# Reordering of the Strassen A-side sums, of the down-weight splitting, and of the final step's product additions

A Trainium2 kernel in raw Bass, reviewed for correctness before it was run.

## The reference

~~~python
import numpy as np
import jax
import jax.numpy as jnp
def _softmax(x, axis=-1):
    return jax.nn.softmax(x, axis=axis)
def _gelu(x):
    return jax.nn.gelu(x, approximate=True)
def _silu(x):
    return jax.nn.silu(x)
def _sigmoid(x):
    return jax.nn.sigmoid(x)
def _layernorm(x, axis=-1, eps=1e-05):
    m = jnp.mean(x, axis=axis, keepdims=True)
    v = jnp.var(x, axis=axis, keepdims=True)
    return (x - m) / jnp.sqrt(v + eps)
def _scatter_add(tgt, idx, src, axis=0):
    return tgt.at[idx].add(src)
def _segment_sum(src, seg, n):
    return jax.ops.segment_sum(src, seg, n)
kernel_name = 'mk_recurrent_d1_jaxref_r2_9564ea'
def setup_inputs(seed: int=0):
    np.random.seed(seed)
    _w = jnp.asarray
    def _L0_attn_setup():
        import jax, jax.numpy as jnp
        import numpy as np
        D_MODEL = 1024
        N_HEADS = 16
        HEAD_DIM = D_MODEL // N_HEADS
        SCALE = HEAD_DIM ** (-0.5)
        key = jax.random.key(seed)
        ks = jax.random.split(key, 9)
        B, L, D = (4, 2048, D_MODEL)
        s = 1.0 / np.sqrt(D)
        inp = {'x': jax.random.normal(ks[0], (B, L, D), dtype=jnp.float32)}
        inp['Wq'] = jax.random.normal(ks[1], (D, D), dtype=jnp.float32) * s
        inp['bq'] = jnp.zeros((D,), dtype=jnp.float32)
        inp['Wk'] = jax.random.normal(ks[2], (D, D), dtype=jnp.float32) * s
        inp['bk'] = jnp.zeros((D,), dtype=jnp.float32)
        inp['Wv'] = jax.random.normal(ks[3], (D, D), dtype=jnp.float32) * s
        inp['bv'] = jnp.zeros((D,), dtype=jnp.float32)
        inp['Wo'] = jax.random.normal(ks[4], (D, D), dtype=jnp.float32) * s
        inp['bo'] = jnp.zeros((D,), dtype=jnp.float32)
        return inp
    _L0_attn_in = _L0_attn_setup()
    def _L0_ffn_setup():
        import jax, jax.numpy as jnp
        import numpy as np
        E = 8
        K = 2
        CAP = 256
        H = 1024
        F = 4096
        key = jax.random.key(seed)
        ks = jax.random.split(key, 6)
        inp = {'hidden_states': jax.random.normal(ks[0], (2, 512, H), jnp.float32), 'router_w': jax.random.normal(ks[1], (E, H), jnp.float32) * (0.01 / np.sqrt(H)), 'w1': jax.random.normal(ks[2], (F, H), jnp.float32) * (1.0 / np.sqrt(H)), 'b1': jax.random.normal(ks[3], (F,), jnp.float32) * 0.01, 'w2': jax.random.normal(ks[4], (H, F), jnp.float32) * (1.0 / np.sqrt(F)), 'b2': jax.random.normal(ks[5], (H,), jnp.float32) * 0.01}
        return inp
    _L0_ffn_in = _L0_ffn_setup()
    _d = {'L0_attn_x': _L0_attn_in['x'], 'L0_attn_Wq': _L0_attn_in['Wq'], 'L0_attn_bq': _L0_attn_in['bq'], 'L0_attn_Wk': _L0_attn_in['Wk'], 'L0_attn_bk': _L0_attn_in['bk'], 'L0_attn_Wv': _L0_attn_in['Wv'], 'L0_attn_bv': _L0_attn_in['bv'], 'L0_attn_Wo': _L0_attn_in['Wo'], 'L0_attn_bo': _L0_attn_in['bo'], 'L0_ffn_router_w': _L0_ffn_in['router_w'], 'L0_ffn_w1': _L0_ffn_in['w1'], 'L0_ffn_b1': _L0_ffn_in['b1'], 'L0_ffn_w2': _L0_ffn_in['w2'], 'L0_ffn_b2': _L0_ffn_in['b2']}
    _x0 = _d['L0_attn_x']
    _d['L0_attn_x'] = jax.random.normal(jax.random.fold_in(jax.random.key(seed), 1), (4, 1024, 1024), dtype=_x0.dtype)
    del _x0
    return _d
def reference(L0_attn_x, L0_attn_Wq, L0_attn_bq, L0_attn_Wk, L0_attn_bk, L0_attn_Wv, L0_attn_bv, L0_attn_Wo, L0_attn_bo, L0_ffn_router_w, L0_ffn_w1, L0_ffn_b1, L0_ffn_w2, L0_ffn_b2):
    def _L0_attn_ref(x, Wq, bq, Wk, bk, Wv, bv, Wo, bo):
        import jax, jax.numpy as jnp
        import numpy as np
        D_MODEL = 1024
        N_HEADS = 16
        HEAD_DIM = D_MODEL // N_HEADS
        SCALE = HEAD_DIM ** (-0.5)
        B, L, D = x.shape
        H, Hd = (N_HEADS, HEAD_DIM)
        q = jnp.einsum('bld,ed->ble', x, Wq) + bq
        k = jnp.einsum('bld,ed->ble', x, Wk) + bk
        v = jnp.einsum('bld,ed->ble', x, Wv) + bv
        phi_q = jax.nn.elu(q) + 1.0
        phi_k = jax.nn.elu(k) + 1.0
        phi_q = phi_q.reshape(B, L, H, Hd)
        phi_k = phi_k.reshape(B, L, H, Hd)
        v = v.reshape(B, L, H, Hd)
        kv_sum = jnp.cumsum(phi_k * v, axis=1)
        context = (phi_q * kv_sum).reshape(B, L, D) * SCALE
        return jnp.einsum('bld,ed->ble', context, Wo) + bo
    def _L0_ffn_ref(hidden_states, router_w, w1, b1, w2, b2):
        import jax, jax.numpy as jnp
        import numpy as np
        E = 8
        K = 2
        CAP = 256
        H = 1024
        F = 4096
        orig_shape = hidden_states.shape
        x = hidden_states.reshape(-1, H)
        N = x.shape[0]
        logits = x @ router_w.T
        probs = jax.nn.softmax(logits, axis=-1)
        top_p, top_i = jax.lax.top_k(probs, K)
        expert_flat = top_i.T.reshape(-1)
        probs_flat = top_p.T.reshape(-1)
        token_idx = jnp.tile(jnp.arange(N), K)
        onehot = (expert_flat[:, None] == jnp.arange(E)[None, :]).astype(jnp.int32)
        pos = jnp.take_along_axis(jnp.cumsum(onehot, axis=0), expert_flat[:, None], axis=1)[:, 0] - 1
        keep = pos < CAP
        dest = expert_flat * CAP + pos
        dest_m = jnp.where(keep, dest, E * CAP)
        buf = jnp.zeros((E * CAP, H), x.dtype).at[dest_m].set(x[token_idx], mode='drop')
        h = jax.nn.gelu(buf @ w1.T + b1, approximate=False) @ w2.T + b2
        gathered = jnp.where(keep[:, None], h[jnp.where(keep, dest, 0)], 0.0) * probs_flat[:, None]
        out = jnp.zeros_like(x).at[token_idx].add(gathered)
        return out.reshape(orig_shape)
    x = L0_attn_x
    xn = _layernorm(x, axis=-1)
    s = _L0_attn_ref(xn, L0_attn_Wq, L0_attn_bq, L0_attn_Wk, L0_attn_bk, L0_attn_Wv, L0_attn_bv, L0_attn_Wo, L0_attn_bo)
    g = _silu(_L0_ffn_ref(xn, L0_ffn_router_w, L0_ffn_w1, L0_ffn_b1, L0_ffn_w2, L0_ffn_b2))
    x = x + s * g
    return x
_drawn_inputs = setup_inputs
def setup_inputs(seed=0):
    import zlib
    import numpy as np
    out = dict(_drawn_inputs(seed))
    spreads = {'L0_attn_bq': (0.0, 0.432),
     'L0_attn_bk': (0.0, 0.333),
     'L0_attn_bv': (0.0, 0.1),
     'L0_attn_bo': (0.0, 2.0)}
    factors = {'L0_ffn_b1': 8.0, 'L0_ffn_b2': 8.0}
    for name, (base, spread) in spreads.items():
        noise = np.random.default_rng([zlib.crc32(name.encode()), seed]).standard_normal(out[name].shape)
        drawn = base * np.exp(spread * noise) if base else spread * noise
        out[name] = jnp.asarray(drawn.astype(out[name].dtype))
    for name, factor in factors.items():
        out[name] = (out[name] * factor).astype(out[name].dtype)
    return out
~~~

## The kernel before

This version passed the check below.

Parts that the change does not touch are left out, as marked.

~~~python
from contextlib import ExitStack
import numpy as np
import concourse.bass as bass
from concourse import mybir
F32 = mybir.dt.float32
F16 = mybir.dt.float16
I32 = mybir.dt.int32
U32 = mybir.dt.uint32
ALU = mybir.AluOpType
ACT = mybir.ActivationFunctionType
AX = mybir.AxisListType
ds = bass.ds
P = 128
TOKENS, D, F = 4096, 1024, 4096
SEQ = 1024
EXPERTS, TOPK, CAPACITY = 8, 2, 256
HEAD_DIM = 64
SCALE = HEAD_DIM ** -0.5
EPS = 1e-5
TILES = TOKENS // P
TOKEN_BLOCKS = TOKENS // 512
SEQ_TILES = SEQ // P
CH = D // P
SLOTS = EXPERTS * CAPACITY
SLOT_TILES = SLOTS // P
BLOCK = 512
BLOCKS = SLOTS // BLOCK
WIDE = SLOTS + P
NO_ROW = 8192
GF = 512
ATT_GROUPS, FFN_GROUPS = D // GF, F // GF
GROUPS = ATT_GROUPS + FFN_GROUPS
HALVES = 2
STEPS = HALVES * GROUPS
QUADS = 2 * STEPS
PAIRS = 4
HALF_TILES = SLOT_TILES // HALVES
XS, WS, KVS = 2.0 ** 5, 2.0 ** 8, 2.0 ** 4
WM, CS, HS = 2.0 ** 6, 1.0, 2.0 ** 2
HI, LO = 0, 1
PASSES = ((HI, HI), (HI, LO), (LO, HI))
UP = (1, 2, 6, 7, 5, 4, 3)
DOWN = (2, 1, 6, 5, 3, 7, 4)
A_OF = {1: "11", 2: "12", 3: "S4", 4: "22", 5: "S1", 6: "S2", 7: "S3"}
B_OF = {1: "11", 2: "21", 3: "22", 4: "T4", 5: "T1", 6: "T2", 7: "T3"}
A_NAMES = ("11", "12", "S2", "S1", "S4", "S3", "22")
UP_A = [A_OF[p] for p in UP]
DOWN_A = [A_OF[p] for p in DOWN]
C11, C12, C21, C22 = range(4)
DOWN_INTO = (C11, C11, C21, C22, C12, C22, C21)
DOWN_STARTS = (True, True, False, False, False, True, False)
# ... lines 52 to 64 left out
def build(nc, x, x_t, w_kv, router, w_up, w_down, b_k, b_v, b_q, b_o, b_1, b_2, out):
    kvs_dram = nc.dram_tensor("kvs_dram", (CH, P, WIDE), F32, kind="Internal").ap()
    s_dram = nc.dram_tensor("s_dram", (SLOT_TILES, P, D), F32, kind="Internal").ap()
    meta_dram = nc.dram_tensor("meta_dram", (SLOTS, 2), I32, kind="Internal").ap()
    xop_dram = nc.dram_tensor("xop_dram", (7, P, 2, 4, BLOCK), F16, kind="Internal").ap()
    xraw_dram = nc.dram_tensor("xraw_dram", (2, P, 2, 4, 2 * BLOCK), F16, kind="Internal").ap()
    up_dram = nc.dram_tensor("up_dram", (2 * GROUPS, 7, P, 2, BLOCK), F16, kind="Internal").ap()
    up_sums = nc.dram_tensor("up_sums", (2 * GROUPS, P, 4, BLOCK), F32, kind="Internal").ap()
    down_sums = nc.dram_tensor("down_sums", (GROUPS, P, 4, 2 * BLOCK), F32, kind="Internal").ap()
    down_dram = nc.dram_tensor("down_dram", (GROUPS, 7, P, 2, 2, BLOCK), F16, kind="Internal").ap()
    x_tiles = x.rearrange("(t p) d -> t p d", p=P)
    win_dram = kvs_dram.rearrange("c p s -> p c s")
    with ExitStack() as ctx:
        def sb(name, shape, dt):
            return ctx.enter_context(nc.sbuf_tensor(name, shape, dt))
        def sem(name):
            return ctx.enter_context(nc.semaphore(name))
# ... lines 82 to 97 left out
        US, DS = 4, 3
# ... lines 99 to 108 left out
        HOLE = BLOCK // 2
        KQ = 3
# ... lines 111 to 117 left out
        X_AT = {"11": (0, 0), "21": (4, 0), "22": (4, BLOCK), "T3": (0, 3 * BLOCK), "T1": (0, 2 * BLOCK),
                "T2": (4, 2 * BLOCK), "T4": (4, 3 * BLOCK)}
        X_NAMES = list(X_AT)
# ... lines 121 to 127 left out
        UP_AT = {"11": 0, "12": 1, "22": 2, "S1": 0, "S4": 1, "S2": 2, "S3": 3}
        DOWN_AT = {"11": 0, "22": 2, "21": 3, "T2": 0, "T3": 1, "T1": 2, "T4": 3}
        UNITS = [("up", k, c) for k in range(3) for c in range(2)]
# ... lines 131 to 138 left out
        G_STAGE = {"11": 0, "12": 1, "S4": 1, "22": 2, "21": 3, "S3": 3, "S2": 4, "S1": 5}
# ... lines 140 to 149 left out
        WL = 9
# ... lines 151 to 171 left out
        EARLY, SOON = TOKEN_BLOCKS - 2, TOKEN_BLOCKS + 1
# ... lines 173 to 211 left out
        bank = [ctx.enter_context(nc.psum_tensor(f"pair{i}", [P, 2 * BLOCK], F32)) for i in range(4)]
# ... lines 213 to 253 left out
        phi_ready, ctx_ready = sem("phi_ready"), sem("ctx_ready")
        g_sum, g_hi, g_lo = sem("g_sum"), sem("g_hi"), sem("g_lo")
        down_done, down_added = sem("down_done"), sem("down_added")
        row_loaded, s_stored = sem("row_loaded"), sem("s_stored")
        copied = sem("copied")
        gate_ready, fin_ready = sem("gate_ready"), sem("fin_ready")
        fs_loaded = [sem(f"fs_loaded{i}") for i in range(HALF_TILES)]
        fin_stored = [sem(f"fin_stored{i}") for i in range(PAIRS)]
        block = ctx.enter_context(nc.Block())
        INV_XW = 1.0 / (XS * WS)
        INV_XM = 1.0 / (XS * WM)
# ... lines 265 to 270 left out
        def made(k):
            return ("11", "22", "12", "S2", "S1", "S4", "S3") if in_line(k) else DOWN_A_ORDER
        DOWN_A_ORDER = tuple(DOWN_A)
        def made_count(k, name):
            return 7 * k + made(k).index(name) + 1
        def ended_before(k):
            return k - 1 if k % (2 * GROUPS) and (k % 2 == 0 or k % (2 * GROUPS) == 1) else None
# ... lines 278 to 286 left out
                return {3: (0,), 4: (1,), 5: (2,), 6: (3,)}
            return {3: (0,), 5: (1,)}
        def downs_in(k):
            if k == 0:
                return 0, (0, 1)
            if k % 2 and k < 2 * GROUPS:
                return (k - 1) // 2, {2 * GROUPS - 1: (4, 5, 6), 2 * GROUPS - 3: ()}.get(k, (2, 3))
            if k == 2 * GROUPS - 2:
                return k // 2 - 1, (2, 3, 4, 5, 6)
            return k // 2 - 1, (4, 5, 6) if 0 < k < 2 * GROUPS else ()
        def behind_adds(k):
            return {2 * FFN_GROUPS: (6,), 2 * GROUPS - 2: (5, 6), 2 * GROUPS - 1: (5, 6)}.get(k, ())
        VALUES = ("11", "22", "12", "21")
        LAST = STEPS - 1
        def last_at(j, t):
            return 14 * LAST + 14 * (t // 2) + 2 * j + t % 2
        LAST_TILES = (0, 1, 4, 5, 2, 3, 6, 7)
        def chain_bank(k):
            return out_bank(k % 2)
        def other_bank(k):
            return out_bank(1 - k % 2)
        P7_BANK, P4_BANK = out_bank(2), out_bank(3)
        DOWN_IN_CHAIN = (False, True, True, True, True, False, False)
        def down_banks(j, h):
            return bank[h if DOWN_IN_CHAIN[j] else 2 + h]
        def quad_before(n):
            return 2 * n + (1 if n % GROUPS == GROUPS - 1 else 2)
        def scores(u):
            return bank[2][0:EXPERTS + 1, u * BLOCK:(u + 1) * BLOCK]
        def by_token(u):
            n = (BLOCK // P) * (EXPERTS + 1)
            return bank[0][:, u * BLOCK:u * BLOCK + n].rearrange("p (t e) -> p t e", e=EXPERTS + 1)
        TRANSPOSED, KEPT = (bank[1], bank[3]), (bank[2], bank[3])
        def all_chunks(pair):
            return pair[:, :].rearrange("p (c t) -> p c t", c=CH)
        WKV_BEHIND = ((), (), (0,), (1, 2), (3, 4), (5, 6, 7, 8), (9, 10, 11), (12, 13, 14, 15))
# ... lines 323 to 328 left out
        def _(sp):
# ... lines 330 to 377 left out
            def load_up_op(a):
# ... lines 379 to 382 left out
                if name[0] == "S":
                    stored(sp, UNITS.index(("up", k, 1)) + 1)
                src = (up_sums if name[0] == "S" else w_up)[k, :, UP_AT[name], :]
                sp.dma_start(up_stage[a % US], src).then_inc(up_loaded[a % US], 16)
            def load_down_op(d):
# ... lines 388 to 391 left out
                if name[0] == "T":
                    stored(sp, UNITS.index(("down", n, 3)) + 1)
                src = (down_sums[n] if name[0] == "T" else w_down[n].rearrange("p (b c) n -> p b (c n)", b=4))
                sp.dma_start(down_stage[d % DS], src[:, DOWN_AT[name], :]).then_inc(down_loaded[d % DS], 16)
# ... lines 396 to 438 left out
            def save_x_sum(i, name):
                sp.wait_ge(xsum_lo, 16)
                sp.dma_start(xop_dram[X_NAMES.index(name)], t_stage[:, i]).then_inc(xsum_saved, 16)
            for d in range(DS):
                load_down_op(d)
# ... lines 444 to 459 left out
            for n in range(GROUPS - 1):
                for j in range(7):
                    save_up(2 * n + 3, (j,))
                    save_down(n + 1, downs_under(n).get(j, ()))
                if n == 0:
                    sp.wait_ge(down_added, 10)
                    load_row(b_o)
                if n == GROUPS - 3:
# ... lines 468 to 494 left out
            load_s(0, range(PAIRS))
            sp.wait_ge(down_added, 14 * (GROUPS - 1))
            load_row(b_2)
            for j in range(7):
# ... lines 499 to 518 left out
        def _(pool):
# ... lines 520 to 590 left out
            def save_s(n, sums):
                half = n // GROUPS
                for c, added in sums:
                    pool.wait_ge(down_added, 14 * n + added)
                    tile = HALF_TILES * half + PAIRS * (c // 2)
                    e = slice((c % 2) * BLOCK, (c % 2 + 1) * BLOCK)
                    pool.dma_start(s_dram[tile:tile + PAIRS, :, e].rearrange("t p e -> p t e"), acc[:, :, c, :])\
                      .then_inc(s_stored, 16)
            FIRST_SUMS, LAST_SUMS = ((C11, 4), (C12, 10)), ((C22, 12), (C21, 14))
# ... lines 600 to 616 left out
            def add_rows(half, i):
                st = HALF_TILES * half + i
                pool.wait_ge(fin_ready, HALF_TILES + LAST_TILES.index(i) + 1 if half else i + 1)
                pool.indirect_dma_start(
                    out, bass.IndirectOffsetOnAxis(ap=meta_s[:, st, 0:1].bitcast(U32), axis=0), fs(i, half), None,
                    bounds_check=TOKENS - 1, oob_is_err=False, compute_op=ALU.add).then_inc(fin_stored[i % PAIRS], 16)
            pool.wait_ge(meta_loaded, 16)
            pool.wait_ge(copied, 16 * 64)
            for i in range(PAIRS):
                add_rows(0, i)
            for i in range(PAIRS, HALF_TILES):
                pool.wait_ge(fin_stored[i - PAIRS], 16)
                pool.dma_start(fs(i, 0), s_dram[i]).then_inc(fs_loaded[i], 16)
            for i in range(PAIRS, HALF_TILES):
# ... lines 631 to 633 left out
            pool.wait_ge(s_stored, 128)
            for i in range(PAIRS, HALF_TILES):
                pool.dma_start(fs(i, 1), s_dram[HALF_TILES + i]).then_inc(fs_loaded[i], 16)
            for i in LAST_TILES:
                add_rows(1, i)
            for i in range(PAIRS):
                pool.wait_ge(fin_stored[i], 64)
        @block.scalar
        def _(act):
# ... lines 643 to 686 left out
            def tile(t, u, first=False):
                def exp_k(half):
# ... lines 689 to 692 left out
                    nc.scalar.activation(k_raw[:, e], k_raw[:, e], ACT.Relu).then_inc(kexp_ready, 1)
                if not first:
                    exp_k(0)
                at = act.value_load(start_i[0:1, ds(t + 2, 1)], min_val=0, max_val=SLOTS)
                for s in (0, 2):
                    act.wait_ge(stage_done, 5 * t + 4 + 1 + s + 1)
                    apart(act)
                    read_selected(copy, 1 - u, s, 2 + (u + 1 + s) % 2, ds(at, P), stage_act)
                    if s == 0 and not first:
                        exp_k(1)
                if first:
# ... lines 704 to 706 left out
                def high_x():
                    act.wait_ge(kx_ready, t + 3)
                    nc.scalar.activation(x_hl[u][:, HI, :], x_in[u], ACT.Copy, scale=XS).then_inc(kxhi_ready, 1)
                if not first:
                    high_x()
                for half in range(2):
# ... lines 713 to 735 left out
            def high_down(n, j):
                d = 7 * n + j
                act.wait_ge(down_loaded[d % DS], 16 * (d // DS + 1))
                if n:
                    act.wait_ge(down_done, 28 * (n - 1) + 4 * j + 4)
                    act.wait_ge(down_saved[j], 16 * n)
                elif j == 4:
                    stored(act, len(UNITS))
                nc.scalar.activation(down_ring[:, j, :, HI, :], down_stage[d % DS].rearrange("p (c n) -> p c n", c=2),
# ... lines 745 to 749 left out
            def keep_p1(k):
                if k:
                    act.wait_ge(quad_sum, 4 * (k - 1) + 3)
                keep_product(k, 0, copy_a, UP.index(1))
            def keep_p16(k):
                if k:
                    act.wait_ge(quad_sum, 4 * (k - 1) + 2)
                keep_product(k, 1, copy_b, UP.index(6))
            def keep_p165(k):
                act.wait_ge(quad_sum, 4 * k + 1)
                keep_product(k, 2, copy_a, UP.index(5))
            KVQS = [(k, i) for k in range(QUADS) if is_attention(k // 2) for i in range(4)]
            KVQ_HALF = len(KVQS) // HALVES
# ... lines 763 to 769 left out
            def value(k, i):
                name = VALUES[i]
                if name == "21":
                    act.wait_ge(up_done, 7 * k + UP.index(3) + 1)
                    if k:
                        act.wait_ge(g_lo, made_count(k - 1, "S3"))
                    src = chain_bank(k)
                else:
# ... lines 778 to 780 left out
                if is_attention(k // 2):
                    a = 4 * attention_quad(k) + i
                    to = ("S2", "S1")[i % 2]
                    if i < 2:
                        if k:
                            act.wait_ge(g_lo, made_count(k - 1, to))
                    else:
                        act.wait_ge(phi_ready, a - 1)
                    nc.scalar.activation(g_block(to), src, ACT.Exp, bias=bq_c[:, col:col + 1], scale=INV_XM)
                    nc.scalar.activation(g_block(name), src, ACT.Relu, bias=bq_c[:, col:col + 1], scale=INV_XM)\
                      .then_inc(hidden, 1)
                    ahead = a + KQ - 1
                    if a % KVQ_HALF and ahead // KVQ_HALF == a // KVQ_HALF:
                        load_kvq(ahead)
                else:
                    nc.scalar.activation(g_block(name), src, ACT.Gelu, bias=b1_c[:, col:col + 1], scale=INV_XM)\
                      .then_inc(hidden, 1)
            def high_g(k, name):
                n = k // 2
                if name[0] == "S":
                    act.wait_ge(g_sum, 4 * k + ("S3", "S2", "S4", "S1").index(name) + 1)
                elif is_attention(n):
                    act.wait_ge(ctx_ready, 4 * attention_quad(k) + VALUES.index(name) + 1)
                else:
                    act.wait_ge(hidden, 4 * k + VALUES.index(name) + 1)
                if n:
                    act.wait_ge(down_done, 28 * n if in_line(k) else 28 * (n - 1) + 4 * DOWN_A.index(name) + 4)
                nc.scalar.activation(g_ops[:, A_NAMES.index(name), k % 2, HI, :], g_block(name), ACT.Copy,
                                     scale=CS if is_attention(n) else HS).then_inc(g_hi, 1)
            def gate(half, i):
                act.wait_ge(meta_loaded, 16)
                act.wait_ge(fs_loaded[i], 16 * (half + 1))
                nc.scalar.activation(fs(i, half), fs(i, half), ACT.Silu,
                                     scale=meta_s[:, HALF_TILES * half + i, 1:2].bitcast(F32)).then_inc(gate_ready, 1)
            def gate_weights():
                act.wait_ge(scaled, 1)
# ... lines 817 to 832 left out
            def quad(k):
# ... lines 834 to 838 left out
                if finishing:
                    for i in range(PAIRS):
                        gate(0, i)
                    keep_p16(k)
                if e is not None:
                    for name in ("S2", "S1", "S4", "S3"):
                        high_g(e, name)
                if ups:
# ... lines 847 to 852 left out
                if ups:
                    high_up(k + 1, 1)
                if not before and not finishing:
                    keep_p16(k)
                if ups:
# ... lines 858 to 870 left out
                if in_line(k):
                    high_g(k, "22")
                for j in set(downs[-2:-1]) - set(behind_adds(k)):
                    high_down(m, j)
                value(k, 2)
# ... lines 876 to 879 left out
                if in_line(k):
                    high_g(k, "12")
                if not late:
                    value(k, 3)
                for j in set(downs[-1:]) - set(behind_adds(k)):
                    high_down(m, j)
                if ups:
                    high_up(k + 1, 6)
                if k == 2 * GROUPS + 2:
                    for i in range(PAIRS, HALF_TILES):
                        gate(0, i)
                if k % (2 * GROUPS) == 2 * FFN_GROUPS - 2:
# ... lines 892 to 895 left out
                    for a in range(KQ):
                        load_kvq(KVQ_HALF * half + a)
            def down(n):
                half = n // GROUPS
                last = n % GROUPS == GROUPS - 1
                k = 2 * n + 2
                ups = half == 0 and not last
                if last:
                    for i in behind_adds(2 * n + 1):
                        high_down(n, i)
                    high_g(2 * n + 1, "S2")
                    for name in ("S1", "S4", "S3"):
                        high_g(2 * n + 1, name)
                for j in range(7):
                    if not last:
                        for i in behind_adds(k)[j:j + 1]:
                            high_down(n, i)
                        high_g(k, DOWN_A[j])
                    if ups:
                        high_up(2 * n + 3, j)
                        for i in downs_under(n).get(j, ()):
                            high_down(n + 1, i)
            for half in range(HALVES):
                n0 = half * GROUPS
                quad(2 * n0)
                quad(2 * n0 + 1)
                for n in range(n0, n0 + GROUPS):
                    if n < n0 + GROUPS - 1:
                        quad(2 * n + 2)
                    down(n)
                    if n < n0 + GROUPS - 1:
# ... lines 927 to 930 left out
        def _(dve):
# ... lines 932 to 1102 left out
            def tile(t, u, g, first=False):
# ... lines 1104 to 1139 left out
                for half in range(2):
# ... lines 1141 to 1147 left out
                    nc.vector.tensor_tensor(v_raw[:, e[half]], v_raw[:, e[half]], k_exp[:, e[half]], ALU.mult)\
                      .then_inc(kv_ready, 1)
                    if half == 0 and not first:
                        read_odd(3)
                for half in range(2):
# ... lines 1153 to 1175 left out
            def low_up(k, j):
                a = 7 * k + j
                dve.wait_ge(up_hi, a + 1)
                nc.vector.scalar_tensor_tensor(up_ring(j)[:, LO, :], up_stage[a % US], WM, up_ring(j)[:, HI, :],
                                               ALU.mult, ALU.subtract).then_inc(up_w[j], 16)
            def low_down(n, j):
                d = 7 * n + j
                dve.wait_ge(down_hi, d + 1)
# ... lines 1184 to 1206 left out
            def c11(k):
                dve.wait_ge(up_done, 7 * k + UP.index(2) + 1)
                dve.wait_ge(copy_ready, 3 * k + 1)
                nc.vector.tensor_tensor(in_rows(g_block("11")), copy_a, in_rows(other_bank(k)), ALU.add).then_inc(quad_sum, 1)
            def p167(k):
                dve.wait_ge(up_done, 7 * k + UP.index(7) + 1)
                dve.wait_ge(copy_ready, 3 * k + 2)
                if k:
                    dve.wait_ge(g_lo, made_count(k - 1, "S4"))
                nc.vector.tensor_tensor(in_rows(g_block("12")), copy_b, in_rows(P7_BANK), ALU.add).then_inc(quad_sum, 1)
            def c22(k):
                dve.wait_ge(copy_ready, 3 * k + 3)
                nc.vector.tensor_tensor(in_rows(g_block("22")), copy_a, in_rows(P7_BANK), ALU.add).then_inc(quad_sum, 1)
            def c21(k):
                dve.wait_ge(up_done, 7 * k + UP.index(4) + 1)
                dve.wait_ge(quad_sum, 4 * k + 2)
                nc.vector.tensor_tensor(g_block("12"), g_block("12"), P4_BANK, ALU.add).then_inc(quad_sum, 1)
            def phi(k, i):
                v = g_block(VALUES[i])
                dve.wait_ge(hidden, 4 * k + i + 1)
                nc.vector.scalar_tensor_tensor(v, g_block(("S2", "S1")[i % 2]), 1.0, v, ALU.min, ALU.add).then_inc(phi_ready, 1)
            def times_sums(k, i):
                a = 4 * attention_quad(k) + i
                v = g_block(VALUES[i])
# ... lines 1231 to 1234 left out
            def context(k, i):
                if is_attention(k // 2):
                    phi(k, i)
                    times_sums(k, i)
            def value_ready(k, name):
                i = VALUES.index(name) + 1
                if is_attention(k // 2):
                    dve.wait_ge(ctx_ready, 4 * attention_quad(k) + i)
                else:
                    dve.wait_ge(hidden, 4 * k + i)
            def s3(k):
                value_ready(k, "21")
                nc.vector.tensor_tensor(g_block("S3"), g_block("11"), g_block("21"), ALU.subtract).then_inc(g_sum, 1)
            def s2(k):
                dve.wait_ge(g_sum, 4 * k + 1)
                nc.vector.tensor_tensor(g_block("S2"), g_block("22"), g_block("S3"), ALU.subtract).then_inc(g_sum, 1)
            def s4(k):
                dve.wait_ge(g_sum, 4 * k + 2)
                dve.wait_ge(g_lo, made_count(k, "12"))
                nc.vector.tensor_tensor(g_block("S4"), g_block("12"), g_block("S2"), ALU.subtract).then_inc(g_sum, 1)
            def s1(k):
                nc.vector.tensor_tensor(g_block("S1"), g_block("S2"), g_block("11"), ALU.add).then_inc(g_sum, 1)
            def low_g(k, name):
                dve.wait_ge(g_hi, made_count(k, name))
                to = g_ops[:, A_NAMES.index(name), k % 2, :, :]
                nc.vector.scalar_tensor_tensor(to[:, LO, :], g_block(name), CS if is_attention(k // 2) else HS,
                                               to[:, HI, :], ALU.mult, ALU.subtract).then_inc(g_lo, 1)
            def add_down(n, j, h):
                dve.wait_ge(down_done, 28 * n + 4 * j + 2 * h + 2)
                half, w, c = n // GROUPS, n % GROUPS, DOWN_INTO[j]
                to = acc[:, 2 * h:2 * h + 2, c, :]
                src = down_banks(j, h)[:, :].rearrange("p (t e) -> p t e", t=2)
                if w in (0, FFN_GROUPS) and j in (0, 2, 3, 4):
                    if w:
                        dve.wait_ge(s_stored, 64 * half + 64)
                    elif half == 0:
                        dve.wait_ge(xsum_saved, 64)
                    else:
                        dve.wait_ge(fin_ready, PAIRS if c < 2 else HALF_TILES)
                    dve.wait_ge(row_loaded, 32 * half + (32 if w else 16))
                    scale = 1.0 / ((CS if w else HS) * WM)
                    bias = b_row[:, (c % 2) * BLOCK:(c % 2 + 1) * BLOCK].unsqueeze(1).to_broadcast((P, 2, BLOCK))
                    ins = nc.vector.scalar_tensor_tensor(to, src, scale, bias, ALU.mult, ALU.add)
                else:
                    dve.wait_ge(down_added, 14 * n + 2 * j + h - 1)
                    scale = 1.0 / ((CS if is_attention(n) else HS) * WM)
                    ins = nc.vector.scalar_tensor_tensor(to, src, scale, to, ALU.mult, ALU.add)
                ins.then_inc(down_added, 1)
            def last_add(j, t):
                dve.wait_ge(down_done, 14 * LAST + last_at(j, t) + 1)
                dve.wait_ge(down_added, last_at(j, t) - 1 if j else 14 * LAST)
                to = acc[:, t, DOWN_INTO[j], :]
                nc.vector.scalar_tensor_tensor(to, down_banks(j, t // 2)[:, (t % 2) * BLOCK:(t % 2 + 1) * BLOCK], 1.0 / (CS * WM),
                                               to, ALU.mult, ALU.add).then_inc(down_added, 1)
            def result(half, i, part=None):
                if half:
                    dve.wait_ge(gate_ready, HALF_TILES + LAST_TILES.index(i) + 1)
                    dve.wait_ge(down_added, last_at(4 if i < PAIRS else 5 if part == 1 else 6, i % PAIRS) + 1)
                else:
                    dve.wait_ge(gate_ready, i + 1)
                    dve.wait_ge(down_added, 14 * (GROUPS - 1) + (14 if i >= PAIRS else 10))
                row = acc[:, i % PAIRS, 2 * (i // PAIRS):2 * (i // PAIRS) + 2, :].rearrange("p c e -> p (c e)")
                at = slice(0, D) if part is None else slice(part * BLOCK, (part + 1) * BLOCK)
                ins = nc.vector.tensor_tensor(fs(i, half)[:, at], fs(i, half)[:, at], row[:, at], ALU.mult)
                if part != 1:
                    ins.then_inc(fin_ready, 1)
            def quad(k):
                half, e = k // (2 * GROUPS), ended_before(k)
                ups = half == 0 and (k == 0 or k % 2 == 1 and k < 2 * GROUPS - 1)
                m, downs = downs_in(k)
                last = k % (2 * GROUPS) == 2 * GROUPS - 1
                if e is not None:
                    s3(e)
                    s2(e)
                    s4(e)
                    s1(e)
                    low_g(e, "S2")
                    low_g(e, "S1")
                c11(k)
                if e is not None:
                    low_g(e, "S4")
                    low_g(e, "S3")
                if ups:
                    low_up(k + 1, 0)
                context(k, 0)
                if ups:
                    low_up(k + 1, 1)
                p167(k)
                finishing = k == 2 * GROUPS + 1
                if finishing:
                    result(0, 0)
                if ups:
                    low_up(k + 1, 2)
                for j in downs[:-3]:
                    low_down(m, j)
                if in_line(k):
                    low_g(k, "11")
                if ups:
                    low_up(k + 1, 3)
                c22(k)
                if finishing:
                    result(0, 1)
                for j in downs[-3:-2]:
                    low_down(m, j)
                context(k, 1)
                if ups:
                    low_up(k + 1, 4)
                c21(k)
                if finishing:
                    result(0, 2)
                if in_line(k):
                    low_g(k, "22")
                for j in set(downs[-2:-1]) - set(behind_adds(k)):
                    low_down(m, j)
                context(k, 2)
                if ups:
                    low_up(k + 1, 5)
                if not last:
                    context(k, 3)
                if finishing:
                    result(0, 3)
                if in_line(k):
                    low_g(k, "12")
                for j in set(downs[-1:]) - set(behind_adds(k)):
                    low_down(m, j)
                if ups:
                    low_up(k + 1, 6)
            def down(n):
                half = n // GROUPS
                last = n % GROUPS == GROUPS - 1
                k = 2 * n + 2
                ups = half == 0 and not last
                for j in range(7):
                    add_down(n, j, 0)
                    low = {3: (0, 1), 4: (2, 3), 5: (4,), 6: (5,)}.get(j, ()) if n == GROUPS else (j - 1,) if j else ()
                    for i in () if last else low:
                        low_g(k, DOWN_A[i])
                        if i == 0:
                            s4(k)
                            s1(k)
                    add_down(n, j, 1)
                    if n == GROUPS and j < 2:
                        for i in range(PAIRS + 2 * j, PAIRS + 2 * j + 2):
                            result(0, i)
                    for i in behind_adds(k)[j:j + 1]:
                        low_down(n, i)
                    if j == (2 if n == GROUPS else 0) and not last:
                        s3(k)
                        s2(k)
                    if ups:
                        low_up(2 * n + 3, j)
                        for i in downs_under(n).get(j, ()):
                            low_down(n + 1, i)
                if not last:
                    low_g(k, DOWN_A[6])
            def last_down(n):
                half, e = n // GROUPS, 2 * n + 1
                phi(e, 3)
                for at in range(14):
                    if half:
                        j, h = at % 7, at // 7
                        if at == 0:
                            times_sums(e, 3)
                            s3(e)
                        last_add(j, 2 * h)
                        if at == 0:
                            s2(e)
                        if at == 13:
                            result(half, 6, 0)
                        last_add(j, 2 * h + 1)
                        if at == 0:
                            low_g(e, "S2")
                        if at == 12:
                            result(half, 6, 1)
                            result(half, 7, 1)
                    else:
                        j, h = at // 2, at % 2
                        if at == 0:
                            times_sums(e, 3)
                            s3(e)
                        add_down(n, j, h)
                        for i in behind_adds(e)[at - 4:at - 3] if at >= 4 else ():
                            low_down(n, i)
                    if at == 0:
                        if not half:
                            s2(e)
                    elif at == 1:
                        if not half:
                            low_g(e, "S2")
                        s4(e)
                        s1(e)
                        low_g(e, "S1")
                    elif at < 4:
                        low_g(e, ("S4", "S3")[at - 2])
                    if half:
                        for i in {5: (0,), 8: (1,), 9: (4,), 10: (5,), 11: (2,), 12: (3,), }.get(at, ()):
                            result(half, i)
                if half:
                    result(half, 7, 0)
            for half in range(HALVES):
                n0 = half * GROUPS
                quad(2 * n0)
                quad(2 * n0 + 1)
                for n in range(n0, n0 + GROUPS):
                    if n < n0 + GROUPS - 1:
                        quad(2 * n + 2)
                        down(n)
                        quad(2 * n + 3)
                    else:
                        last_down(n)
        @block.tensor
        def _(pe):
            mm = nc.tensor.matmul
            pe.wait_ge(const_ready, 1)
# ... lines 1449 to 1651 left out
            def down_tile(n, j, t, chunks=(0, 1)):
                for c in chunks:
                    for i, (a, b) in enumerate(PASSES):
                        ins = mm(down_banks(j, t // 2)[:, (t % 2) * BLOCK:(t % 2 + 1) * BLOCK],
                                 g_ops[:, A_NAMES.index(DOWN_A[j]), c, a, t * P:(t + 1) * P], down_ring[:, j, c, b, :],
                                 start=(DOWN_STARTS[j] and c == 0 and i == 0), stop=(c == 1 and i == 2),
                                 skip_group_check=True)
# ... lines 1659 to 1669 left out
            def first_chunks(n):
                for j in range(2):
                    pe.wait_ge(down_w[j], 16 * (n + 1))
                    pe.wait_ge(g_lo, made_count(2 * n, DOWN_A[j]))
                    if j == 0:
                        pe.wait_ge(down_added, 14 * n)
                    for t in range(PAIRS):
                        if j:
                            quad_read(n, t)
                        down_tile(n, j, t, (0,))
            def down(n):
# ... lines 1681 to 1683 left out
                for j in range(7):
                    pe.wait_ge(down_w[j], 16 * (n + 1))
                    pe.wait_ge(g_lo, made_count(2 * n + 1, DOWN_A[j]))
                    for t in range(PAIRS):
                        e = 14 * n + 2 * j + t // 2
                        if t % 2 == 0 and j not in (1, 5) and e >= 2:
                            pe.wait_ge(down_added, e - 1)
                        if j == 1 and not ends:
                            quad_read(n, t)
                        down_tile(n, j, t, (1,) if ends and j < 2 else (0, 1))
            def last_down():
                first_chunks(LAST)
                for h in range(2):
                    for j in range(7):
                        pe.wait_ge(down_w[j], 16 * (LAST + 1))
                        pe.wait_ge(g_lo, made_count(2 * LAST + 1, DOWN_A[j]))
                        for t in (2 * h, 2 * h + 1):
                            if j in (2, 3, 4, 6):
                                pe.wait_ge(down_added, last_at(j, t) - 1)
                            down_tile(LAST, j, t, (0, 1) if j > 1 else (1,))
            for half in range(HALVES):
                n0 = half * GROUPS
                quad(2 * n0)
                quad(2 * n0 + 1)
                for n in range(n0, n0 + GROUPS):
                    if n < n0 + GROUPS - 1:
                        quad(2 * n + 2)
                    if n < LAST:
                        down(n)
                    else:
                        last_down()
                    if n < n0 + GROUPS - 1:
                        quad(2 * n + 3)
def kernel(L0_attn_x, L0_attn_Wq, L0_attn_bq, L0_attn_Wk, L0_attn_bk, L0_attn_Wv, L0_attn_bv, L0_attn_Wo,
# ... lines 1718 to 1744 left out
    args = [nc.dram_tensor(n, a.shape, F32, kind="ExternalInput").ap() for n, a in arrays.items()]
    out = nc.dram_tensor("out", (TOKENS, D), F32, kind="ExternalOutput").ap()
# ... lines 1747 to 1750 left out
~~~

## The change

The change retimes the vector engine's work around the down projection. S1 is formed before S4, because S1 needs only S2 and "11" while S4 must wait for the buffer of "12" to be free. In `down`, the late halves of the down weights are split two products later, behind the third and fourth additions. In the final step the chained products 1 and 2 are added before product 0, so the PE can extend the chain sooner, and `last_at` becomes the common numbering of that new order.

~~~diff
--- before.py
+++ after.py
@@ -298,9 +298,10 @@
             return {2 * FFN_GROUPS: (6,), 2 * GROUPS - 2: (5, 6), 2 * GROUPS - 1: (5, 6)}.get(k, ())
         VALUES = ("11", "22", "12", "21")
         LAST = STEPS - 1
         def last_at(j, t):
-            return 14 * LAST + 14 * (t // 2) + 2 * j + t % 2
+            return 14 * LAST + 14 * (t // 2) + 2 * LAST_ADDS.index(j) + t % 2
+        LAST_ADDS = (1, 2, 0, 3, 4, 5, 6)
         LAST_TILES = (0, 1, 4, 5, 2, 3, 6, 7)
         def chain_bank(k):
             return out_bank(k % 2)
         def other_bank(k):
@@ -797,9 +798,9 @@
                       .then_inc(hidden, 1)
             def high_g(k, name):
                 n = k // 2
                 if name[0] == "S":
-                    act.wait_ge(g_sum, 4 * k + ("S3", "S2", "S4", "S1").index(name) + 1)
+                    act.wait_ge(g_sum, 4 * k + ("S3", "S2", "S1", "S4").index(name) + 1)
                 elif is_attention(n):
                     act.wait_ge(ctx_ready, 4 * attention_quad(k) + VALUES.index(name) + 1)
                 else:
                     act.wait_ge(hidden, 4 * k + VALUES.index(name) + 1)
@@ -907,9 +908,9 @@
                     for name in ("S1", "S4", "S3"):
                         high_g(2 * n + 1, name)
                 for j in range(7):
                     if not last:
-                        for i in behind_adds(k)[j:j + 1]:
+                        for i in behind_adds(k)[j - 2:j - 1] if j >= 2 else ():
                             high_down(n, i)
                         high_g(k, DOWN_A[j])
                     if ups:
                         high_up(2 * n + 3, j)
@@ -1281,9 +1282,9 @@
                     ins = nc.vector.scalar_tensor_tensor(to, src, scale, to, ALU.mult, ALU.add)
                 ins.then_inc(down_added, 1)
             def last_add(j, t):
                 dve.wait_ge(down_done, 14 * LAST + last_at(j, t) + 1)
-                dve.wait_ge(down_added, last_at(j, t) - 1 if j else 14 * LAST)
+                dve.wait_ge(down_added, last_at(j, t) - 1)
                 to = acc[:, t, DOWN_INTO[j], :]
                 nc.vector.scalar_tensor_tensor(to, down_banks(j, t // 2)[:, (t % 2) * BLOCK:(t % 2 + 1) * BLOCK], 1.0 / (CS * WM),
                                                to, ALU.mult, ALU.add).then_inc(down_added, 1)
             def result(half, i, part=None):
@@ -1305,10 +1306,10 @@
                 last = k % (2 * GROUPS) == 2 * GROUPS - 1
                 if e is not None:
                     s3(e)
                     s2(e)
+                    s1(e)
                     s4(e)
-                    s1(e)
                     low_g(e, "S2")
                     low_g(e, "S1")
                 c11(k)
                 if e is not None:
@@ -1369,15 +1370,15 @@
                     low = {3: (0, 1), 4: (2, 3), 5: (4,), 6: (5,)}.get(j, ()) if n == GROUPS else (j - 1,) if j else ()
                     for i in () if last else low:
                         low_g(k, DOWN_A[i])
                         if i == 0:
+                            s1(k)
                             s4(k)
-                            s1(k)
                     add_down(n, j, 1)
                     if n == GROUPS and j < 2:
                         for i in range(PAIRS + 2 * j, PAIRS + 2 * j + 2):
                             result(0, i)
-                    for i in behind_adds(k)[j:j + 1]:
+                    for i in behind_adds(k)[j - 2:j - 1] if j >= 2 else ():
                         low_down(n, i)
                     if j == (2 if n == GROUPS else 0) and not last:
                         s3(k)
                         s2(k)
@@ -1389,49 +1390,53 @@
                     low_g(k, DOWN_A[6])
             def last_down(n):
                 half, e = n // GROUPS, 2 * n + 1
                 phi(e, 3)
-                for at in range(14):
-                    if half:
-                        j, h = at % 7, at // 7
-                        if at == 0:
-                            times_sums(e, 3)
-                            s3(e)
-                        last_add(j, 2 * h)
-                        if at == 0:
-                            s2(e)
-                        if at == 13:
-                            result(half, 6, 0)
-                        last_add(j, 2 * h + 1)
-                        if at == 0:
-                            low_g(e, "S2")
-                        if at == 12:
-                            result(half, 6, 1)
-                            result(half, 7, 1)
-                    else:
-                        j, h = at // 2, at % 2
-                        if at == 0:
-                            times_sums(e, 3)
-                            s3(e)
-                        add_down(n, j, h)
-                        for i in behind_adds(e)[at - 4:at - 3] if at >= 4 else ():
-                            low_down(n, i)
-                    if at == 0:
-                        if not half:
-                            s2(e)
-                    elif at == 1:
-                        if not half:
-                            low_g(e, "S2")
-                        s4(e)
-                        s1(e)
-                        low_g(e, "S1")
-                    elif at < 4:
-                        low_g(e, ("S4", "S3")[at - 2])
-                    if half:
-                        for i in {5: (0,), 8: (1,), 9: (4,), 10: (5,), 11: (2,), 12: (3,), }.get(at, ()):
-                            result(half, i)
-                if half:
-                    result(half, 7, 0)
+                times_sums(e, 3)
+                s3(e)
+                s2(e)
+                if half == 0:
+                    add_down(n, 0, 0)
+                    low_g(e, "S2")
+                    add_down(n, 0, 1)
+                    add_down(n, 1, 0)
+                    s1(e)
+                    add_down(n, 1, 1)
+                    low_g(e, "S1")
+                    s4(e)
+                    for j in range(2, 7):
+                        add_down(n, j, 0)
+                        if j < 4:
+                            low_g(e, ("S4", "S3")[j - 2])
+                            low_down(n, behind_adds(e)[j - 2])
+                        add_down(n, j, 1)
+                    return
+                last_add(1, 0)
+                low_g(e, "S2")
+                last_add(1, 1)
+                s1(e)
+                last_add(2, 0)
+                low_g(e, "S1")
+                last_add(2, 1)
+                last_add(0, 0)
+                last_add(0, 1)
+                s4(e)
+                for j in range(3, 7):
+                    for t in range(2):
+                        last_add(j, t)
+                    if j < 5:
+                        low_g(e, ("S4", "S3")[j - 3])
+                finished = {1: (0,), 2: (1,), 0: (4,), 3: (5,), 4: (2,), 5: (3,)}
+                for j in LAST_ADDS:
+                    for t in range(2, PAIRS):
+                        last_add(j, t)
+                        if j == 6:
+                            result(half, PAIRS + t, 0)
+                    for i in finished.get(j, ()):
+                        result(half, i)
+                    if j == 5:
+                        for i in (6, 7):
+                            result(half, i, 1)
             for half in range(HALVES):
                 n0 = half * GROUPS
                 quad(2 * n0)
                 quad(2 * n0 + 1)
@@ -1698,9 +1703,9 @@
                         pe.wait_ge(down_w[j], 16 * (LAST + 1))
                         pe.wait_ge(g_lo, made_count(2 * LAST + 1, DOWN_A[j]))
                         for t in (2 * h, 2 * h + 1):
                             if j in (2, 3, 4, 6):
-                                pe.wait_ge(down_added, last_at(j, t) - 1)
+                                pe.wait_ge(down_added, last_at(j - 1, t) + 1)
                             down_tile(LAST, j, t, (0, 1) if j > 1 else (1,))
             for half in range(HALVES):
                 n0 = half * GROUPS
                 quad(2 * n0)
~~~

## The check

The check is the build for the chip, then a run in the instruction-level simulator with its race detector on. The run must end, and the outputs must be finite and agree with the reference within bounds. The ways it can end:

A. it passes
B. a data race: two accesses to the same memory (SBUF, PSUM or DRAM) that nothing orders, a PSUM bank conflict among them
C. a semaphore race: a wait that different increments can meet, or an increment or clear that is not ordered with a wait and can change what the wait sees
D. deadlock or hang: instructions wait on each other for ever, whether the build finds the cycle, the simulator stops, or the run times out
E. NaN or inf turns up in an output or on the way
F. wrong values: finite, but they differ from the reference by more than the check allows
G. a read of memory that was never written or still holds another tile's data, or an access out of bounds
H. the build refuses the kernel: no space, an operand or instruction that the hardware rules do not allow, or a check of the builder such as low-precision accumulation
I. the chip stops the program with an error

## The review, before the run

Constants: GROUPS = 10, STEPS = 20, LAST = 19, PAIRS = 4. `DOWN_A` = 12, 11, S2, S1, S4, S3, 22. Products 1 to 4 accumulate in place in `bank[h]`. Products 0, 5 and 6 use `bank[2+h]`.

**1. `s1` directly behind `s2`.** `quad` now issues `s3(e)`, `s2(e)`, `s1(e)`, `s4(e)`. The body of `s1` has no wait, yet it reads `g_block("S2")`, which `s2` has just written. Formerly `s4` stood between them, and its `dve.wait_ge(g_sum, 4 * k + 2)` covered both. That wait stayed in `s4`, which now comes afterwards.

The rest of the code treats same-engine read-after-write as needing a semaphore: `s2` waits for S3, `c21` waits for `p167`, and `last_add` waits on `down_added`. The Trainium skill's "VectorE: DVE Perf Modes" page also says the pipeline drain does not make such a read safe. The first occurrence is quad(1), where `ended_before(1)` = 0.

In `down`, `low_g(k, DOWN_A[0])` before `s1` waits only for "12", so S2 is not ordered there either. In `last_down` both branches run `low_g(e, "S2")` first. ACT's `high_g` for S2 waits on `g_sum`, so `s1` is ordered there.

**2. `last_add` against the PE.** `last_at` now follows `LAST_ADDS = (1, 2, 0, 3, 4, 5, 6)`, but the PE's `last_down` still runs `for j in range(7)`. `down_done` therefore still counts products in the order 0, 1, 2. The unchanged line `dve.wait_ge(down_done, 14 * LAST + last_at(j, t) + 1)` mixes the two orders:
- `last_add(1, 0)` waits for 533, which is product 0, t 0. Product 1, t 0 ends at 535.
- `last_add(2, 0)` waits for 535. Product 2, t 0 ends at 537.
- `last_add(0, 0)` waits for 537 and needs only 533, which is safe.
- From j = 3 the numbers agree. The second half repeats the error: `last_add(1, 2)` waits for 547 and needs 549.

The DVE may therefore read `bank[0]` while the PE writes it. For product 2 the PE is released by `last_at(1, 0) + 1` = 267 and g_lo "S2". The DVE then runs `last_add(1, 1)` and `s1`, and reads the same half bank. Nothing orders that read with the six matmuls. It is a PSUM race, and C21 could miss a product.

**Checked and found safe**
- `g_sum`: `high_g` uses S3, S2, S1, S4, matching the DVE's issue order at all sites.
- S4 overwrites the slot of "12". `s4` still waits for g_lo "12".
- Late splits: for n = 7 and 8 both engines use `[j - 2:j - 1]`. ACT's `high_down` before `high_g(DOWN_A[2])` matches the DVE's `low_down` before `low_g(DOWN_A[2])`. For n = 9, products 5 and 6 are split behind j = 2 and 3, before the PE needs them.
- PE `last_at(j - 1, t) + 1` names the addition of the preceding product. For j = 6 that is product 5, which shares its bank.
- Product 5 overwrites product 0's bank. Product 4's wait on add 3 lies after add 0 in the new order.
- `acc`: the two additions into C11 are four apart, and the wait covers all but the immediately preceding addition.
- `down_added` still gets 14 per half of the final step. The results run 0, 1, 4, 5, 2, 3, 6, 7, matching `LAST_TILES`. Part 1 of tiles 6 and 7 follows add 5 and part 0 follows add 6.
- Deadlock: S2 is split before add 2, S1 before add 3, S4 after add 3, S3 after add 4. Each comes before the addition that needs its product, so no cycle appears.
- Shapes, dtypes and space do not change.

Least trust: `s1` in `quad`, which would trip first. The `down_done` wait in `last_add` is an independent cross-engine race even if the same-engine one were tolerated.

Chances: A 4%, B 89%, C 2%, D 1%, E 0.5%, F 2.5%, G 0.5%, H 0.3%, I 0.2%.

Forecast: B.

## The result

The version failed with a data race.

~~~text
RaceCondition: Single-core race (core 0)
READ(arena) without proper synchronization with prior op WRITE(arena) which is DVE instruction #898, but this READ is only synchronized with DVE instructions through #897.
Prior Instruction I-7310 : DVE TensorTensor wait:S[g_sum]>=1 out=[dt.float32@arena_set+25600:[[33792, 128], [1, 512]]] in=[dt.float32@arena_set+24576:[[33792, 128], [1, 512]], dt.float32@arena_set+25088:[[33792, 128], [1, 512]]] op=AluOpType.subtract  update:S[g_sum]++1
Current Instruction I-7311 : DVE TensorTensor out=[dt.float32@arena_set+26112:[[33792, 128], [1, 512]]] in=[dt.float32@arena_set+25600:[[33792, 128], [1, 512]], dt.float32@arena_set+23552:[[33792, 128], [1, 512]]] op=AluOpType.add  update:S[g_sum]++1
~~~

## The repair

A later version passed the same check. Against the failing version:

~~~diff
--- before.py
+++ after.py
@@ -1248,18 +1248,19 @@
                 nc.vector.tensor_tensor(g_block("S3"), g_block("11"), g_block("21"), ALU.subtract).then_inc(g_sum, 1)
             def s2(k):
                 dve.wait_ge(g_sum, 4 * k + 1)
                 nc.vector.tensor_tensor(g_block("S2"), g_block("22"), g_block("S3"), ALU.subtract).then_inc(g_sum, 1)
             def s4(k):
                 dve.wait_ge(g_sum, 4 * k + 2)
                 dve.wait_ge(g_lo, made_count(k, "12"))
                 nc.vector.tensor_tensor(g_block("S4"), g_block("12"), g_block("S2"), ALU.subtract).then_inc(g_sum, 1)
             def s1(k):
+                dve.wait_ge(g_sum, 4 * k + 2)
                 nc.vector.tensor_tensor(g_block("S1"), g_block("S2"), g_block("11"), ALU.add).then_inc(g_sum, 1)
             def low_g(k, name):
                 dve.wait_ge(g_hi, made_count(k, name))
                 to = g_ops[:, A_NAMES.index(name), k % 2, :, :]
                 nc.vector.scalar_tensor_tensor(to[:, LO, :], g_block(name), CS if is_attention(k // 2) else HS,
                                                to[:, HI, :], ALU.mult, ALU.subtract).then_inc(g_lo, 1)
             def add_down(n, j, h):
                 dve.wait_ge(down_done, 28 * n + 4 * j + 2 * h + 2)
                 half, w, c = n // GROUPS, n % GROUPS, DOWN_INTO[j]
@@ -1276,19 +1277,19 @@
                     scale = 1.0 / ((CS if w else HS) * WM)
                     bias = b_row[:, (c % 2) * BLOCK:(c % 2 + 1) * BLOCK].unsqueeze(1).to_broadcast((P, 2, BLOCK))
                     ins = nc.vector.scalar_tensor_tensor(to, src, scale, bias, ALU.mult, ALU.add)
                 else:
                     dve.wait_ge(down_added, 14 * n + 2 * j + h - 1)
                     scale = 1.0 / ((CS if is_attention(n) else HS) * WM)
                     ins = nc.vector.scalar_tensor_tensor(to, src, scale, to, ALU.mult, ALU.add)
                 ins.then_inc(down_added, 1)
             def last_add(j, t):
-                dve.wait_ge(down_done, 14 * LAST + last_at(j, t) + 1)
+                dve.wait_ge(down_done, 28 * LAST + 14 * (t // 2) + 2 * j + t % 2 + 1)
                 dve.wait_ge(down_added, last_at(j, t) - 1)
                 to = acc[:, t, DOWN_INTO[j], :]
                 nc.vector.scalar_tensor_tensor(to, down_banks(j, t // 2)[:, (t % 2) * BLOCK:(t % 2 + 1) * BLOCK], 1.0 / (CS * WM),
                                                to, ALU.mult, ALU.add).then_inc(down_added, 1)
             def result(half, i, part=None):
                 if half:
                     dve.wait_ge(gate_ready, HALF_TILES + LAST_TILES.index(i) + 1)
                     dve.wait_ge(down_added, last_at(4 if i < PAIRS else 5 if part == 1 else 6, i % PAIRS) + 1)
                 else:
~~~

## Which parts matter

Each of these was run through the same check:

- only the part of the repair at lines 1257 to 1257 (from `nc.vector.tensor_tensor(g_block("S1"), g_block("S2"), g_block("11"), A`) of the failing version: failed with a data race ("PsumBankConflict: PSUM bank conflict (core 0): DVE READ(pair0) and the earlier PE WRITE(pair0) both use PSUM bank 0, partitions 0-31, and nothing orders them: the earlier instruction is PE instruction #9157 and engine DVE is only synchronized with PE instructions through #9151. Two engines may not access one 2048-byte PSUM bank within the same 32-partition quadrant at the same time, reads included and whether or not their bytes overlap (here partitions 0-127 on PE and 0-127 on DVE): the bank is one single-ported RAM per partition and the hardware does no")
- only the part of the repair at lines 1285 to 1285 (from `dve.wait_ge(down_done, 14 * LAST + last_at(j, t) + 1)`) of the failing version: failed with a data race, as before

## Why

Two independent faults stand in the changed code. The first one reached stopped the run.

**Fault 1, the one in the message: `s1` lost its ordering after `s2`.** The body of `s1` in the failing version has no wait:

`nc.vector.tensor_tensor(g_block("S1"), g_block("S2"), g_block("11"), ALU.add).then_inc(g_sum, 1)`

It reads S2, which `s2` writes. Before the change, `s4` ran between them. Its `dve.wait_ge(g_sum, 4 * k + 2)` waits for the increment of `s2`, so `s1` was covered by a wait that belonged to `s4`. The change moved `s1` in front of `s4`, and the wait stayed behind.

The message can be counted out. The prior instruction waits for `S[g_sum]>=1`, which is `4 * k + 1` with k = 0. `ended_before(0)` is None and `ended_before(1)` is 0, so this is the `s3(e)`, `s2(e)`, `s1(e)` sequence in quad(1).
- The prior instruction writes 25600 from 24576 and 25088. With blocks 512 apart in `G_STAGE` order, that is S2 = "22" − S3.
- The current instruction reads 25600 and 23552 and writes 26112, which is S1 = S2 + "11". It shows no wait.
- The DVE is synchronized through #897. Counted in code order that is `s3`, for which `s2` waited. `s2` itself is #898 and is not covered.

**Fault 2, hidden behind the first: `last_add` waits by the wrong order.** The change made `last_at` follow `LAST_ADDS = (1, 2, 0, 3, 4, 5, 6)`, the order of the additions. The line `dve.wait_ge(down_done, 14 * LAST + last_at(j, t) + 1)` still used it to count finished products. The PE produces those in `for j in range(7)`.

With LAST = 19, `last_add(1, 0)` waits for 266 + 266 + 1 = 533, which is product 0, tile 0. Product 1, tile 0 is 535. `last_add(2, 0)` waits for 535 and needs 537. The other half is short in the same way.

The run with only the `s1` repair shows this fault. A DVE read of pair0, bank 0, is synchronized with the PE through #9151, while the write is #9157. If only matmuls take numbers, the distance of 6 fits `last_add(1, 0)`: three matmuls for product 0, tile 1, then three for product 1, tile 0.

**The repair.** The new `dve.wait_ge(g_sum, 4 * k + 2)` in `s1` orders it after the increment of `s2`, wherever `s1` is called. The new `28 * LAST + 14 * (t // 2) + 2 * j + t % 2 + 1` counts in the PE's order: 535 for product 1, tile 0, and 537 for product 2, tile 0. Both lines are true cures, since each waits for the completion of the data that is read.

The part runs show that both are needed. With the `s1` wait alone the check fails on the PSUM conflict, and with the `last_add` line alone it fails as before. Everything else in the change stayed and passed: the `high_g` order, the later splitting of down weights, `LAST_ADDS`, and the PE's `last_at(j - 1, t) + 1`.

**Not settled.** The second message does not name which `last_add` made the read. No run shows whether the one for product 2 would also be reported, or what values would have come out.

## On a chip

The second fault would do harm whenever the two accesses overlap: the Trainium skill's page "PSUM — Partial Sum Buffer" says that such a collision is not arbitrated, raises an error and mostly gives the reader wrong data, and by the code an early read can also miss part of the product. For the first fault, "VectorE: DVE Perf Modes" says that back-to-back VectorE instructions do not make a read after a write safe, but its stale reads were of a `[P,1]` scalar and of a tile's tail, so whether this full-width read would go stale is not shown.

## The review in hindsight

The review named both faults and forecast the right letter. The deciding step was asking which wait had made `s1` safe before. It found that the wait sat in `s4`, "which now comes afterwards", and named quad(1) with `ended_before(1)` = 0 as the first occurrence. The message confirms that place by `S[g_sum]>=1`.

The second step worked `last_at` out against the PE's unchanged loop and got 533 where 535 was needed, and 547 where 549 was needed. The repaired formula gives 535 and 549. The review also ranked them rightly: `s1` trips first and the `last_add` wait is an independent cross-engine race, which the two part runs bear out. The places it listed under "Checked and found safe" all stayed in the version that passed.

## What to carry to other kernels

When two instructions on one engine are swapped, list what each one reads and writes and find the wait that covers it: a wait in a neighbour's body does not hold back what the engine runs before that neighbour. When a helper that numbers steps is redefined, go through every wait that uses it and ask which engine's order that semaphore counts; here additions and products no longer ran in the same order. Do not stop at the first race, since the run stops there: the check showed the second fault only once the first was repaired.
